# A change to a kernel

A Trainium2 kernel in raw Bass. Each change is traced through the code before it is run; then its result is given, and at the end why.

## The inputs

From the reference program:

~~~python
kernel_name = 'mk_conv_seq_d2_conv_nhwc512_r4_d6e3ec'
~~~

The reference program's inputs, by name, type and shape:

~~~text
x: float32 [8, 32, 32, 128]
L0_conv_ln_scale: float32 [128]
L0_conv_ln_bias: float32 [128]
L0_conv_w_qkv: float32 [128, 384]
L0_conv_b_qkv: float32 [384]
L0_conv_w_out: float32 [128, 128]
L0_conv_b_out: float32 [128]
L1_conv_Win: float32 [128, 128]
L1_conv_b_in: float32 [128]
L1_conv_Wq: float32 [128, 128]
L1_conv_Wk: float32 [128, 128]
L1_conv_Wv: float32 [128, 128]
L1_conv_g1: float32 [128]
L1_conv_be1: float32 [128]
L1_conv_g2: float32 [128]
L1_conv_be2: float32 [128]
L1_conv_Wf1: float32 [128, 256]
L1_conv_bf1: float32 [256]
L1_conv_Wf2: float32 [256, 128]
L1_conv_bf2: float32 [128]
L1_conv_Wout: float32 [128, 128]
L1_conv_bout: float32 [128]
~~~

## The kernel

This version passes the check below. Parts that the changes do not touch are left out, as marked.

~~~python
import concourse.bass as bass
from concourse import mybir
from contextlib import ExitStack
P = 128
IMAGES, SIDE, C = 8, 32, 128
T = SIDE * SIDE
TILES = T // P
HALF = 512
HEADS, HD = 8, 16
PAIRS = HEADS // 2
PARTS = 3
MROW = PARTS * HD
STEPS = PAIRS * TILES
POOL = 4
GRID = SIDE // POOL
POS = GRID * GRID
TOPK = 16
FF = 2 * C
SCALE = HD ** -0.5
SAFE_SQUARES = 60 / SCALE * 2 / 1.02
LN0_EPS, LN1_EPS = 1e-6, 1e-3
RSQRT_MAGIC = float(0x5F3759DF)
AT_LN0, AT_XT, AT_TOKX, AT_XN, AT_Q, AT_K, AT_V = 4, (2, 3), (6, 7), (10, 11), (12, 13), (14, 15), (16, 18)
AT_BOUND, AT_FLAG = (20, 21, 22, 23), 26
AT_AT, AT_TOK, AT_T, AT_Q1, AT_PK, AT_SC, AT_RT, AT_RB = 2, 3, 6, 7, 9, 10, 15, 16
AT_SEL, AT_S2, AT_E2, AT_PT, AT_TOK2, AT_TT2, AT_T2, AT_FF, AT_GELU, AT_OUT = 18, 19, 20, 22, 23, 24, 26, (27, 28), 29, (30, 31)
BEFORE = 17
AFTER = 38
TURNS_0 = PAIRS - 1 + BEFORE
TURNS = PAIRS + BEFORE
KQ_TURN = 10 + sum(TILES * j + 1 <= AT_K[1] for j in range(1, PAIRS))
V_TURN = 12 + sum(TILES * j + 1 <= AT_V[1] for j in range(1, PAIRS))
BEFORE_STEPS = 21
AFTER_STEPS = 43
FIRST_STEPS = 21
def two_layers(nc, x, ln_scale, ln_bias, w_qkv, b_qkv, w_out, b_out, Win, b_in, Wq, Wk, Wv, g1, be1, g2, be2,
               Wf1, bf1, Wf2, bf2, Wout, bout, out):
    fp32, f32r, bf16, i32 = mybir.dt.float32, mybir.dt.float32r, mybir.dt.bfloat16, mybir.dt.int32
    ALU = mybir.AluOpType
    ACT = mybir.ActivationFunctionType
    AX = mybir.AxisListType
# ... lines 42 to 44 left out
    with ExitStack() as ctx:
        def sb(name, shape, dt=fp32):
            return ctx.enter_context(nc.sbuf_tensor(name, shape, dt))
        def sem(name):
            return ctx.enter_context(nc.semaphore(name))
        wqkv_s, wo_s, win_s = sb("wqkv_s", [P, 3 * C]), sb("wo_s", [P, C]), sb("win_s", [P, C])
        wq1_s, wkv1_s, wf1_s = sb("wq1_s", [P, C]), sb("wkv1_s", [P, 2 * C]), sb("wf1_s", [P, FF])
        wf2_s, wout_s = sb("wf2_s", [P, 2, C]), sb("wout_s", [P, C])
        cols = sb("cols", [P, 12])
        LNS, LNB, BQ, BK, G1, BE1, G2, BE2, BO, BF2 = (cols[:, i:i + 1] for i in (0, 1, 2, 3, 4, 5, 6, 7, 10, 11))
        rows = sb("rows", [P, 3, C])
# ... lines 56 to 61 left out
        head_mask = sb("head_mask", [P, HEADS])
        below = sb("below", [POS, POS])
        iota_i, iota_f = sb("iota_i", [POS, TOPK], i32), sb("iota_f", [POS, TOPK])
        ones_row, ones_col = sb("ones_row", [1, POS]), sb("ones_col", [P, 1])
        k_ones = sb("k_ones", [1, T])
        X, xn, xT, xnT = sb("X", [P, TILES, C]), sb("xn", [P, TILES, C]), sb("xT", [P, T]), sb("xnT", [P, T])
        squares, head_mask_b = sb("squares", [P, 2, T], bf16), sb("head_mask_b", [P, HEADS], bf16)
        peak, above, flag = sb("peak", [HEADS, 8]), sb("above", [P, 1]), sb("flag", [1, 1], i32)
        no_maximum = sb("no_maximum", [1, T])
        st0, ln0 = sb("st0", [P, TILES, 6]), sb("ln0", [P, 8, TILES])
        tokx_new, tokx = sb("tokx_new", [P, TILES, C]), sb("tokx", [P, TILES, C])
        qh, ql, kh, kl = (sb(n, [P, T], f32r) for n in ("qh", "ql", "kh", "kl"))
        v_new = sb("v_new", [P, TILES, C])
        Qs = sb("Qs", [P, PAIRS, T], f32r)
        Ks = sb("Ks", [P, HEADS, T], f32r)
        Va = sb("Va", [P, TILES, HEADS, 32])
        Pr = sb("Pr", [P, 2, 2, T])
        mx, mneg = sb("mx", [P, HEADS * TILES]), sb("mneg", [HEADS * TILES, P], f32r)
        Ot, rden = sb("Ot", [P, HALF]), sb("rden", [P, 16])
        attn, attnT = sb("attn", [P, TILES, C]), sb("attnT", [P, T])
        tok, that, tT, q1T = sb("tok", [P, TILES, C]), sb("that", [P, TILES, C]), sb("tT", [P, T]), sb("q1T", [P, T])
        st1, ln1 = sb("st1", [P, TILES, 6]), sb("ln1", [P, 8, TILES])
        pooled, pkT, pkv = sb("pooled", [P, POS]), sb("pkT", [P, POS]), sb("pkv", [POS, 2 * C])
        bd_all = sb("bd_all", [P, HEADS, POS])
        r8, r1, rrow, red = sb("r8", [P, 8]), sb("r1", [P, 1]), sb("rrow", [1, P]), sb("red", [1, POS])
        rB, rsel, rcol = sb("rB", [POS, POS]), sb("rsel", [POS, POS]), sb("rcol", [POS, 1])
        rgt, rank, hot = sb("rgt", [POS, POS]), sb("rank", [POS, 1]), sb("hot", [POS, HEADS, TOPK])
        bd_k, bd_v = sb("bd_k", [P, HEADS, TOPK]), sb("bd_v", [P, HEADS, HD])
        m2, den2 = sb("m2", [P, TILES * HEADS]), sb("den2", [P, TILES * HEADS])
        E2, E2T = sb("E2", [P, TILES * HEADS, TOPK]), sb("E2T", [P, T])
        tok2, tok2T = sb("tok2", [P, TILES, C]), sb("tok2T", [P, T])
        hT, Y = sb("hT", [P, 2, T]), sb("Y", [P, TILES, C])
        S = ctx.enter_context(nc.psum_tensor("S", [P, 2, T], fp32))
        O = ctx.enter_context(nc.psum_tensor("O", [P, HALF], fp32))
        A = ctx.enter_context(nc.psum_tensor("A", [P, HALF], fp32))
        BC = [ctx.enter_context(nc.psum_tensor(f"BC{i}", [P, HALF], fp32)) for i in range(2)]
# ... lines 98 to 101 left out
        consts = sem("consts")
# ... lines 103 to 107 left out
        b_drained = [sem("b_drained"), sem("c_drained")]
# ... lines 109 to 115 left out
        stack_in = [sem(f"stack_in{j}") for j in range(PAIRS)]
        mrow_in = sem("mrow_in")
        max_filled, max_drained, mneg_ready, max_turned = sem("max_filled"), sem("max_drained"), sem("mneg_ready"), sem("max_turned")
        scores_ready, probs_ready, pv_done, o_copied = sem("scores_ready"), sem("probs_ready"), sem("pv_done"), sem("o_copied")
        e2_exp, e2_ready, gelu_ready = sem("e2_exp"), sem("e2_ready"), sem("gelu_ready")
        pooled_ready, hot_ready = sem("pooled_ready"), sem("hot_ready")
        out_done = sem("out_done")
        sp_passed, pool_passed, pe_passed, dve_passed = sem("sp_passed"), sem("pool_passed"), sem("pe_passed"), sem("dve_passed")
        STACK_DMAS = 2 * (2 * PARTS + 1)
        MAX_TILES = HEADS * TILES
        QKV_DMAS, WEIGHT_DMAS = 5, 19
        FIRST_ACT, FIRST_DVE = 4, 13
        FIRST = [A, O, BC[0], BC[1], S[:, 0, 0:HALF], S[:, 0, HALF:T], S[:, 1, 0:HALF], S[:, 1, HALF:T]]
        def next_turn(turns):
            turns[1] += 1
            return turns[0] + turns[1]
        def half(t, h):
            return t[:, h * HALF:(h + 1) * HALF]
        def tiles4(t, h):
            return t[:, 4 * h:4 * h + 4, :]
        def flat4(t, h):
            return tiles4(t, h).rearrange("p a c -> p (a c)")
        def wait_for_flag(eng, base):
            if isinstance(base, int) and base == 0:
                eng.wait_ge(first_dve, FIRST_DVE)
            else:
                eng.wait_ge(a_drained, base)
        block = ctx.enter_context(nc.Block())
        @block.sync
        def _(sp):
            def load_x(n, xt_drained, turns):
                if not (isinstance(n, int) and n == 0):
                    sp.wait_ge(xn_ready, n)
                    sp.wait_ge(xt_drained, turns)
                src = x_v[n] if isinstance(n, int) else x_v[bass.ds(n, 1)].rearrange("o p t c -> (o p) t c")
                sp.dma_start(X[:, :, :], src).then_inc(x_in, 16)
            def stack(n, j, k_drained, turns):
                sp.wait_ge(k_drained, turns)
                if not (isinstance(n, int) and n == 0):
                    sp.wait_ge(scores_ready, 2 * STEPS * (n - 1) + 2 * TILES * (j + 1))
                for a in range(2):
                    r = HD * (2 * j + a)
                    for part, (q, k) in enumerate(((qh, kh), (qh, kl), (ql, kh))):
                        d = 64 * a + HD * part
                        sp.dma_start(Qs[d:d + HD, j, :].bitcast(fp32), q[r:r + HD, :].bitcast(fp32)).then_inc(stack_in[j], 16)
                        sp.dma_start(Ks[d:d + HD, 2 * j + a, :].bitcast(fp32), k[r:r + HD, :].bitcast(fp32)).then_inc(stack_in[j], 16)
                    d = 64 * a + MROW
                    sp.dma_start(Qs[d:d + 1, j, :].bitcast(fp32), no_maximum[:, :]).then_inc(stack_in[j], 16)
            def row_maximum(n):
                sp.wait_ge(mneg_ready, n + 1)
                for h in range(HEADS):
                    r = 64 * (h % 2) + MROW
                    sp.dma_start(Qs[r:r + 1, h // 2, :].rearrange("o (t q) -> o t q", t=TILES).bitcast(fp32),
                                 mneg[h * TILES:(h + 1) * TILES, :].bitcast(fp32)).then_inc(mrow_in, 16)
            def store(n):
                sp.wait_ge(b_drained[1], (n + 1) * (AFTER // 2))
                dst = out_v[n] if isinstance(n, int) else out_v[bass.ds(n, 1)].rearrange("o p t c -> (o p) t c")
                sp.dma_start(dst, Y[:, :, :]).then_inc(out_done, 16)
            col = lambda v, s: v[s:s + C].rearrange("(p o) -> p o", o=1)
            load_x(0, None, 0)
            for dst, src in ((LNS, col(ln_scale, 0)), (LNB, col(ln_bias, 0)), (wqkv_s[:, :], w_qkv), (BQ, col(b_qkv, 0)),
                             (BK, col(b_qkv, C))):
                sp.dma_start(dst, src).then_inc(qkv_in, 16)
            for dst, src in ((rows[:, 0, :], b_qkv[2 * C:3 * C].partition_broadcast(P)), (wo_s[:, :], w_out),
                             (win_s[:, :], Win), (wout_s[:, :], Wout),
                             (wf2_s[:, :, :], Wf2.rearrange("(a p) c -> p a c", a=2)), (BO, col(b_out, 0)), (BF2, col(bf2, 0)),
                             (rows[:, 1, :], b_in.partition_broadcast(P)), (rows[:, 2, :], bout.partition_broadcast(P)),
                             (wq1_s[:, :], Wq), (wkv1_s[:, 0:C], Wk), (wkv1_s[:, C:2 * C], Wv), (wf1_s[:, :], Wf1),
                             (G1, col(g1, 0)), (BE1, col(be1, 0)), (G2, col(g2, 0)), (BE2, col(be2, 0)),
                             (cols[:, 8:9], col(bf1, 0)), (cols[:, 9:10], col(bf1, C))):
                sp.dma_start(dst, src).then_inc(weights_in, 16)
            sp.wait_ge(consts, 9)
            sp.wait_ge(vsetup, 1)
            for h in range(HEADS):
                r = 64 * (h % 2) + MROW
                sp.dma_start(Ks[r:r + 1, h, :].bitcast(fp32), k_ones[:, :]).then_inc(stack_in[h // 2], 16)
            load_x(1, first_act, 2)
            for j in range(PAIRS):
                stack(0, j, first_dve, 4)
            def image(n, base, first=False, last=False, load=True):
                wait_for_flag(sp, base)
                sp.sem_inc(sp_passed, 1)
                with sp.If(sp.value_load(flag[0:1, 0:1], min_val=0, max_val=HEADS) > 0):
                    row_maximum(n)
                with sp.Else():
                    sp.sem_inc(mrow_in, 16 * HEADS)
                k_turn = base + (0 if first else 1) + KQ_TURN
                if load and not last:
                    load_x(n + 2, a_drained, base + (0 if first else 1) + 2)
                if not last:
                    for j in range(PAIRS - 1):
                        stack(n + 1, j, a_drained, k_turn)
                if not first:
                    store(n - 1)
                if not last:
                    stack(n + 1, PAIRS - 1, a_drained, k_turn)
            image(0, 0, first=True)
            with sp.Fori(1, IMAGES - 2) as n:
                image(n, TURNS_0 + (n - 1) * TURNS)
            image(IMAGES - 2, TURNS_0 + (IMAGES - 3) * TURNS, load=False)
            image(IMAGES - 1, TURNS_0 + (IMAGES - 2) * TURNS, last=True)
            store(IMAGES - 1)
            sp.wait_ge(out_done, 16 * IMAGES)
        @block.gpsimd
        def _(pool):
            def wait(signal, value):
                pool.wait_ge(signal, value)
                pool.sem_inc(pool_passed, 1)
            def step(n, ins):
                ins.then_inc(consts, 1)
                pool.wait_ge(consts, n)
            step(1, pool.memset(ident[:, :], 0.0))
            step(2, pool.affine_select(out=ident[:, :], in_=ident[:, :], compare_op=ALU.not_equal, fill=1.0, base=0,
# ... lines 229 to 234 left out
            step(6, pool.memset(below[:, :], 1.0))
            step(7, pool.affine_select(out=below[:, :], in_=below[:, :], compare_op=ALU.is_gt, fill=0.0, base=0,
                                       pattern=[[-1, POS]], channel_multiplier=1))
            step(8, pool.iota(iota_i[:, :], pattern=[[1, TOPK]], base=0, channel_multiplier=0))
            pool.memset(Ks[:, :, :].bitcast(fp32), 0.0)
            step(9, pool.memset(Qs[:, :, :].bitcast(fp32), 0.0))
            step(10, pool.memset(Va[:, :, :, :], 1.0))
            def normalise(dst, src, ln, ready, need, done):
                wait(ready, need)
                for t in range(TILES):
                    ins = pool.tensor_scalar(dst[:, t, :], src[:, t, :], ln[:, 0, t:t + 1], ln[:, 1, t:t + 1],
                                             ALU.subtract, ALU.mult)
                ins.then_inc(done, 1)
            def place_v(n, j, v_drained, turns):
                wait(v_drained, turns)
                if not (isinstance(n, int) and n == 0):
                    wait(pv_done, STEPS * (n - 1) + TILES * (j + 1))
                pool.tensor_copy(Va[:, :, 2 * j:2 * j + 2, 0:HD],
                                 v_new[:, :, 2 * HD * j:2 * HD * (j + 1)].rearrange("p t (h d) -> p t h d", h=2))\
                    .then_inc(va_ready, 1)
            def square(n, k_turn):
                wait(a_drained, k_turn)
                for i, part in enumerate((qh, kh)):
                    ins = pool.tensor_tensor(squares[:, i, :], part[:, :].bitcast(fp32), part[:, :].bitcast(fp32), ALU.mult)
                ins.then_inc(squares_ready, 1)
            for j in range(PAIRS):
                place_v(0, j, first_dve, 6)
            def image(n, base, first=False, last=False):
                v_turn = base + (0 if first else 1) + V_TURN
                if not first:
                    place_v(n, PAIRS - 1, a_drained, base)
                    wait(b_drained[1], (n - 1) * (AFTER // 2) + 2)
                if first:
                    wait(first_dve, FIRST_DVE)
                else:
                    wait(a_drained, base)
                pool.tensor_copy(tokx[:, :, :], tokx_new[:, :, :]).then_inc(tokx_moved, 1)
                if not last:
                    normalise(xn, X, ln0, ln0_ready, n + 2, xn_ready)
                    square(n + 1, v_turn - V_TURN + KQ_TURN)
                    place_v(n + 1, 0, a_drained, v_turn)
                    place_v(n + 1, 1, a_drained, v_turn)
                    place_v(n + 1, 2, a_drained, v_turn)
            image(0, 0, first=True)
            with pool.Fori(1, IMAGES - 1) as n:
                image(n, TURNS_0 + (n - 1) * TURNS)
            image(IMAGES - 1, TURNS_0 + (IMAGES - 2) * TURNS, last=True)
        @block.tensor
        def _(pe):
            def b_turn(n, k):
                b, before = k % 2, n * (AFTER // 2) + k // 2
                if not (isinstance(before, int) and before == 0):
                    pe.wait_ge(b_drained[b], before)
                return BC[b], b_filled[b]
            def b_ready(n, k):
                pe.wait_ge(b_drained[k % 2], n * (AFTER // 2) + k // 2 + 1)
            def a_turn(turns):
                k = next_turn(turns)
                if not (isinstance(k, int) and k == 1):
                    pe.wait_ge(a_drained, k - 1)
# ... lines 295 to 350 left out
            def scores(n, s, a):
                j, kb = s // TILES, s % TILES
                before = 2 * STEPS * n + 2 * s + a - 1
                if not (isinstance(before, int) and before <= 0):
                    pe.wait_ge(probs_ready, before)
                if kb == 0 and a == 0:
                    pe.wait_ge(stack_in[j], 32 + 16 * STACK_DMAS * (n + 1))
                for c in range(2):
                    mm = pe.matmul(S[:, a, c * HALF:(c + 1) * HALF], Ks[:, 2 * j + a, kb * P:(kb + 1) * P],
                                   Qs[:, j, c * HALF:(c + 1) * HALF], start=True, stop=True)
                mm.then_inc(scores_ready, 1)
# ... lines 362 to 374 left out
            def turn_o(n, j, turns):
                pe.wait_ge(o_copied, PAIRS * n + j + 1)
                a_turn(turns)
                for t in range(4):
                    mm = pe.transpose(A[:, t * P:(t + 1) * P], Ot[:, t * P:(t + 1) * P], ident[:, :])
                mm.then_inc(a_filled, 1)
            def turn4(bank, filled, src, h):
                for t in range(4):
                    mm = pe.transpose(bank[:, t * P:(t + 1) * P], src[:, 4 * h + t, :], ident[:, :])
                mm.then_inc(filled, 1)
            def by_token(bank, filled, pairs, h):
                for t in range(4):
                    c = (4 * h + t) * P
                    for i, (lhs, w) in enumerate(pairs):
                        mm = pe.matmul(bank[:, t * P:(t + 1) * P], lhs[:, c:c + P], w, start=(i == 0),
                                       stop=(i == len(pairs) - 1))
                mm.then_inc(filled, 1)
            def after_tasks(n, s, attn_turn):
# ... lines 393 to 404 left out
                if s == AT_Q1:
                    for h in range(2):
                        b_ready(n, 4 + h)
                        bank, filled = b_turn(n, 6 + h)
                        pe.matmul(bank[:, :], wq1_s[:, :], half(tT, h), start=True, stop=True).then_inc(filled, 1)
                if s == AT_PK:
                    pe.wait_ge(pooled_ready, n + 1)
                    bank, filled = b_turn(n, 8)
                    pe.matmul(bank[:, 0:POS], wkv1_s[:, 0:C], pooled[:, :], start=True, stop=True).then_inc(filled, 1)
                    bank, filled = b_turn(n, 9)
                    pe.matmul(bank[0:POS, 0:2 * C], pooled[:, :], wkv1_s[:, :], start=True, stop=True).then_inc(filled, 1)
                if AT_SC <= s < AT_SC + PAIRS:
                    j = s - AT_SC
                    if j == 0:
                        b_ready(n, 8)
                        b_ready(n, 6)
                        b_ready(n, 7)
                    for h in range(2):
                        bank, filled = b_turn(n, 10 + 2 * j + h)
                        pe.matmul(bank[:, :], bd_all[:, 2 * j:2 * j + 2, :].rearrange("p a b -> p (a b)"), half(q1T, h),
                                  start=True, stop=True).then_inc(filled, 1)
                if s == AT_RT:
                    b_ready(n, 17)
                    bank, filled = b_turn(n, 18)
                    pe.sem_inc(pe_passed, 1)
                    pe.transpose(bank[0:1, 0:P], r1[:, :], ident[:, :]).then_inc(filled, 1)
                if s == AT_RB:
                    b_ready(n, 18)
                    bank, filled = b_turn(n, 19)
                    pe.matmul(bank[0:POS, 0:POS], ones_row[:, :], red[:, :], start=True, stop=True).then_inc(filled, 1)
                if s == AT_SEL:
                    pe.wait_ge(hot_ready, n + 1)
                    bank, filled = b_turn(n, 20)
                    pe.matmul(bank[:, 0:TOPK], pkv[:, 0:C], hot[:, 0, :], start=True, stop=True).then_inc(filled, 1)
                    bank, filled = b_turn(n, 21)
                    pe.matmul(bank[:, 0:C], hot[:, :, :].rearrange("p a b -> p (a b)"), pkv[:, C:2 * C],
                              start=True, stop=True).then_inc(filled, 1)
                if s == AT_S2:
                    b_ready(n, 20)
                    for h in range(2):
                        by_token(*b_turn(n, 22 + h), [(q1T, bd_k[:, :, :].rearrange("p a b -> p (a b)"))], h)
                if s == AT_PT:
# ... lines 447 to 485 left out
            def by_token_first(bank, lhs, w, h):
                by_token(bank, first_filled, [(lhs, w)], h)
# ... lines 488 to 523 left out
            def image(n, base, first=False, last=False):
                wait_for_flag(pe, base)
                pe.sem_inc(pe_passed, 1)
                with pe.If(pe.value_load(flag[0:1, 0:1], min_val=0, max_val=HEADS) > 0):
                    row_maxima(n)
                with pe.Else():
                    pe.sem_inc(max_filled, MAX_TILES)
                    pe.sem_inc(max_turned, 1)
                turns = [base, 0]
                for s in range(STEPS):
                    scores(n, s, 0)
                    scores(n, s, 1)
                    if s == 1 and not first:
                        turn_o(n - 1, PAIRS - 1, turns)
                    if s > 1 and s % TILES == 1:
                        turn_o(n, s // TILES - 1, turns)
                    if not last:
                        before_tasks(n + 1, turns, s)
                    if not first:
                        after_tasks(n - 1, s, base + 1)
                    if s > 0:
                        weighted(n, s - 1)
                    elif not first:
                        weighted(n - 1, STEPS - 1)
# ... lines 548 to 557 left out
        def _(act):
            def drain_a(turns):
                k = next_turn(turns)
                act.wait_ge(a_filled, k)
            def drain_b(n, k):
                act.wait_ge(b_filled[k % 2], n * (AFTER // 2) + k // 2 + 1)
                return BC[k % 2], b_drained[k % 2]
            def exps(n, s, a):
                act.wait_ge(scores_ready, 2 * STEPS * n + 2 * s + a + 1)
                used = STEPS * n + s - 1
                if a == 0 and not (isinstance(used, int) and used <= 0):
                    act.wait_ge(pv_done, used)
                act.activation(Pr[:, s % 2, a, :], S[:, a, :], ACT.Exp, scale=SCALE).then_inc(probs_ready, 1)
            def before_tasks(n, turns, s):
                if s in AT_XT:
                    drain_a(turns)
                    act.activation(half(xT, AT_XT.index(s)), A[:, :], ACT.Copy).then_inc(a_drained, 1)
                if s in AT_XN:
                    drain_a(turns)
                    act.activation(half(xnT, AT_XN.index(s)), A[:, :], ACT.Identity, bias=LNB, scale=LNS)\
                        .then_inc(a_drained, 1)
                if s in AT_TOKX + AT_Q + AT_K + AT_V + AT_BOUND + (AT_FLAG,):
                    next_turn(turns)
            def after_tasks(n, s):
                if s in (AT_T, AT_T2):
                    g, be, k0 = (G1, BE1, 4) if s == AT_T else (G2, BE2, 30)
                    for h in range(2):
                        bank, drained = drain_b(n, k0 + h)
                        act.activation(half(tT, h), bank[:, :], ACT.Identity, bias=be, scale=g).then_inc(drained, 1)
                if s in (AT_Q1, AT_PT, AT_TT2):
                    dst, k0 = {AT_Q1: (q1T, 6), AT_PT: (E2T, 24), AT_TT2: (tok2T, 28)}[s]
                    for h in range(2):
                        bank, drained = drain_b(n, k0 + h)
                        act.activation(half(dst, h), bank[:, :], ACT.Copy).then_inc(drained, 1)
                if s == AT_S2:
                    for h in range(2):
                        act.wait_ge(b_drained[h], n * (AFTER // 2) + 12)
                    act.activation(E2[:, :, :], E2[:, :, :], ACT.Exp, scale=SCALE).then_inc(e2_exp, 1)
                if s == AT_GELU:
                    for h in range(2):
# ... lines 598 to 611 left out
            def image(n, base, first=False, last=False):
                turns = [base, 0]
                for s in range(STEPS):
                    exps(n, s, 0)
                    exps(n, s, 1)
                    if (s == 1 and not first) or (s > 1 and s % TILES == 1):
                        next_turn(turns)
                    if not last:
                        before_tasks(n + 1, turns, s)
                    if not first:
                        after_tasks(n - 1, s)
# ... lines 623 to 629 left out
        def _(dve):
            def step(own, ins):
                ins.then_inc(own[0], 1)
                own[2] += 1
                dve.wait_ge(own[0], own[1] + own[2])
            def drain_a(turns):
                dve.wait_ge(a_filled, next_turn(turns))
            def drain_b(n, k):
                dve.wait_ge(b_filled[k % 2], n * (AFTER // 2) + k // 2 + 1)
                return BC[k % 2], b_drained[k % 2]
# ... lines 640 to 662 left out
            def drain_tokx(bank, h):
                return dve.tensor_tensor(tiles4(tokx_new, h), bank[:, :].rearrange("p (t c) -> p t c", t=4),
                                         tok_bias[:, :].unsqueeze(1).to_broadcast([P, 4, C]), ALU.add)
            def drain_qk(own, bank, is_k, h):
                hi, lo, bias = (kh, kl, BK) if is_k else (qh, ql, BQ)
                step(own, dve.tensor_scalar(half(hi, h), bank, bias, None, ALU.add))
                return dve.scalar_tensor_tensor(out=half(lo, h), in0=bank, scalar=bias, in1=half(hi, h).bitcast(fp32),
                                                op0=ALU.add, op1=ALU.subtract)
            def drain_v(bank, h):
                return dve.tensor_tensor(tiles4(v_new, h), bank[:, :].rearrange("p (t c) -> p t c", t=4),
                                         rows[:, 0:1, :].to_broadcast([P, 4, C]), ALU.add)
            def bound(own):
                step(own, dve.tensor_reduce(peak[:, 4:6], peak[:, 0:4].rearrange("h (i c) -> h i c", i=2), AX.X, ALU.max))
                step(own, dve.tensor_tensor(peak[:, 6:7], peak[:, 4:5], peak[:, 5:6], ALU.add))
                step(own, dve.tensor_scalar(above[0:HEADS, :], peak[:, 6:7], SAFE_SQUARES, None, ALU.is_gt))
# ... lines 678 to 711 left out
            def row_maxima(n):
                for t in range(TILES):
                    for h in range(HEADS):
                        k = t * HEADS + h
                        dve.wait_ge(max_filled, MAX_TILES * n + k + 1)
                        dve.tensor_reduce(mx[:, h * TILES + t:h * TILES + t + 1], S[:, k % 2, :], AX.X, ALU.max)\
                            .then_inc(max_drained, 1)
                dve.wait_ge(max_turned, n + 1)
                dve.tensor_scalar(mneg[:, :], S[0:MAX_TILES, 0, 0:P], -1.0, None, ALU.mult).then_inc(mneg_ready, 1)
            def copy_o(n, j):
                dve.wait_ge(pv_done, STEPS * n + TILES * (j + 1))
                dve.tensor_copy(Ot[:, :], O[:, :]).then_inc(o_copied, 1)
            def divide_o(n, j, turns, own):
                drain_a(turns)
                o = A[:, :].rearrange("p (t a c e) -> p t a c e", t=4, a=2, c=2)
                r = rden[:, :].rearrange("p (t a c) -> p t a c", t=4, a=2)
                step(own, dve.reciprocal(rden[:, :].rearrange("p (u o) -> p u o", o=1),
                                        A[:, :].rearrange("p (u e) -> p u e", e=32)[:, :, HD:HD + 1]))
                for c in range(2):
                    ins = dve.tensor_tensor(
                        attn[:, 4 * c:4 * c + 4, 2 * HD * j:2 * HD * (j + 1)].rearrange("p t (a d) -> p t a d", a=2),
                        o[:, :, :, c, 0:HD], r[:, :, :, c:c + 1].to_broadcast([P, 4, 2, HD]), ALU.mult)
                ins.then_inc(a_drained, 1)
            def after_tasks(n, own, s):
# ... lines 736 to 752 left out
                if s == AT_T:
                    for h in range(2):
                        dve.wait_ge(b_drained[h], n * (AFTER // 2) + 3)
                    step(own, dve.tensor_reduce(pooled[:, :].rearrange("p (y x) -> p y x", y=GRID),
                                               tT[:, :].rearrange("p (y a x b) -> p y x a b", y=GRID, a=POOL, x=GRID),
                                               AX.XY, ALU.add))
                    dve.tensor_scalar(pooled[:, :], pooled[:, :], 1.0 / POOL ** 2, None, ALU.mult).then_inc(pooled_ready, 1)
                if s == AT_PK:
                    bank, drained = drain_b(n, 8)
                    step(own, dve.tensor_copy(pkT[:, :], bank[:, 0:POS]))
                    dve.tensor_tensor(bd_all[:, :, :], pkT[:, :].unsqueeze(1).to_broadcast([P, HEADS, POS]),
                                      head_mask[:, :].unsqueeze(2).to_broadcast([P, HEADS, POS]), ALU.mult).then_inc(drained, 1)
                    bank, drained = drain_b(n, 9)
                    dve.tensor_copy(pkv[:, :], bank[0:POS, 0:2 * C]).then_inc(drained, 1)
                if AT_SC <= s < AT_SC + PAIRS:
                    j = s - AT_SC
                    for h in range(2):
                        k = 10 + 2 * j + h
                        bank, drained = drain_b(n, k)
                        ins = dve.tensor_reduce(r8[:, 2 * j + h:2 * j + h + 1], bank[:, :], AX.X, ALU.max)
                        if k < 17:
                            ins.then_inc(drained, 1)
                    if j == PAIRS - 1:
                        step(own, ins)
# ... lines 777 to 802 left out
                if s == AT_S2:
                    G = TILES * HEADS // 2
# ... lines 805 to 811 left out
                if s == AT_E2:
                    G = TILES * HEADS // 2
# ... lines 814 to 836 left out
                if s in AT_OUT:
# ... lines 838 to 841 left out
                    dve.tensor_tensor(tiles4(Y, h), bank[:, :].rearrange("p (t c) -> p t c", t=4),
                                      out_bias[:, :].unsqueeze(1).to_broadcast([P, 4, C]), ALU.add).then_inc(drained, 1)
            dve.memset(ones_row[:, :], 1.0)
            dve.memset(ones_col[:, :], 1.0)
            dve.memset(above[:, :], 0.0)
            dve.memset(no_maximum[:, :], 0.0)
            dve.memset(k_ones[:, :], 1.0).then_inc(vsetup, 1)
            dve.wait_ge(consts, 8)
            dve.tensor_copy(head_mask_b[:, :], head_mask[:, :])
            dve.tensor_copy(iota_f[:, :], iota_i[:, :]).then_inc(vsetup, 1)
            own = [first_steps, 0, 0]
            dve.wait_ge(x_in, 16)
# ... lines 854 to 888 left out
            def image(n, base, first=False, last=False):
                wait_for_flag(dve, base)
                dve.sem_inc(dve_passed, 1)
                with dve.If(dve.value_load(flag[0:1, 0:1], min_val=0, max_val=HEADS) > 0):
                    row_maxima(n)
                with dve.Else():
                    dve.sem_inc(max_drained, MAX_TILES)
                    dve.sem_inc(mneg_ready, 1)
                turns = [base, 0]
                own_b = [before_done, n * BEFORE_STEPS, 0]
                own_a = [after_done, (n - 1) * AFTER_STEPS if not first else 0, 0]
                own_o = [att_done, n * PAIRS - (0 if first else 1), 0]
                for s in range(STEPS):
                    if s == 0 and not first:
                        copy_o(n - 1, PAIRS - 1)
                    if s > 0 and s % TILES == 0:
                        copy_o(n, s // TILES - 1)
                    if s == 1 and not first:
                        divide_o(n - 1, PAIRS - 1, turns, own_o)
                    if s > 1 and s % TILES == 1:
                        divide_o(n, s // TILES - 1, turns, own_o)
                    if not last:
                        before_tasks(n + 1, turns, own_b, s)
                    if not first:
                        after_tasks(n - 1, own_a, s)
                assert last or own_b[2] == BEFORE_STEPS
                assert first or own_a[2] == AFTER_STEPS
# ... lines 916 to 925 left out
_INS = ['x', 'L0_conv_ln_scale', 'L0_conv_ln_bias', 'L0_conv_w_qkv', 'L0_conv_b_qkv', 'L0_conv_w_out', 'L0_conv_b_out',
# ... lines 927 to 929 left out
_OUTS = [((8, 32, 32, 128), 'float32')]
def kernel(**inputs):
# ... lines 932 to 937 left out
    for name in _INS:
        a = _np.ascontiguousarray(inputs[name])
        arrays[f"in_{name}_dram"] = a
        args.append(nc.dram_tensor(f"in_{name}_dram", a.shape, _mybir.dt.from_np(a.dtype), kind="ExternalInput").ap())
    for i, (shape, dtype) in enumerate(_OUTS):
        dt = _mybir.dt.from_np(_np.dtype(dtype))
        args.append(nc.dram_tensor(f"out_{i}_dram", shape, dt, kind="ExternalOutput").ap())
# ... lines 945 to 949 left out
~~~

## The check

Each version is built for the chip and then run in the instruction-level simulator with its race detector on. The run must end, and the outputs must be finite and agree with the reference within bounds. A version can fail by a data race, a semaphore race, a deadlock, NaN or inf, wrong values, a read of memory that it has not written, or a refusal by the build. The simulator fills memory that was never written with NaN and refuses most reads of bytes that still belong to an earlier tile.

## Change 1, to the kernel above

~~~diff
--- before.py
+++ after.py
@@ -9,6 +9,7 @@
 HEADS, HD = 8, 16
 PAIRS = HEADS // 2
 PARTS = 3
+ROWS1 = PARTS * 2 * HD
 MROW = PARTS * HD
 STEPS = PAIRS * TILES
 POOL = 4
@@ -22,7 +23,7 @@
 RSQRT_MAGIC = float(0x5F3759DF)
 AT_LN0, AT_XT, AT_TOKX, AT_XN, AT_Q, AT_K, AT_V = 4, (2, 3), (6, 7), (10, 11), (12, 13), (14, 15), (16, 18)
 AT_BOUND, AT_FLAG = (20, 21, 22, 23), 26
-AT_AT, AT_TOK, AT_T, AT_Q1, AT_PK, AT_SC, AT_RT, AT_RB = 2, 3, 6, 7, 9, 10, 15, 16
+AT_AT, AT_TOK, AT_T, AT_Q1, AT_PK, AT_SC, AT_RT, AT_RB = 2, 3, 6, 7, 9, (12, 13, 14, 14), 15, 16
 AT_SEL, AT_S2, AT_E2, AT_PT, AT_TOK2, AT_TT2, AT_T2, AT_FF, AT_GELU, AT_OUT = 18, 19, 20, 22, 23, 24, 26, (27, 28), 29, (30, 31)
 BEFORE = 17
 AFTER = 38
@@ -31,7 +32,7 @@
 KQ_TURN = 10 + sum(TILES * j + 1 <= AT_K[1] for j in range(1, PAIRS))
 V_TURN = 12 + sum(TILES * j + 1 <= AT_V[1] for j in range(1, PAIRS))
 BEFORE_STEPS = 21
-AFTER_STEPS = 43
+AFTER_STEPS = 44
 FIRST_STEPS = 21
 def two_layers(nc, x, ln_scale, ln_bias, w_qkv, b_qkv, w_out, b_out, Win, b_in, Wq, Wk, Wv, g1, be1, g2, be2,
                Wf1, bf1, Wf2, bf2, Wout, bout, out):
@@ -49,6 +50,7 @@
             return ctx.enter_context(nc.semaphore(name))
         wqkv_s, wo_s, win_s = sb("wqkv_s", [P, 3 * C]), sb("wo_s", [P, C]), sb("win_s", [P, C])
         wq1_s, wkv1_s, wf1_s = sb("wq1_s", [P, C]), sb("wkv1_s", [P, 2 * C]), sb("wf1_s", [P, FF])
+        wk3 = sb("wk3", [P, PAIRS, PARTS, 2 * HD])
         wf2_s, wout_s = sb("wf2_s", [P, 2, C]), sb("wout_s", [P, C])
         cols = sb("cols", [P, 12])
         LNS, LNB, BQ, BK, G1, BE1, G2, BE2, BO, BF2 = (cols[:, i:i + 1] for i in (0, 1, 2, 3, 4, 5, 6, 7, 10, 11))
@@ -63,34 +65,39 @@
         below = sb("below", [POS, POS])
         iota_i, iota_f = sb("iota_i", [POS, TOPK], i32), sb("iota_f", [POS, TOPK])
         ones_row, ones_col = sb("ones_row", [1, POS]), sb("ones_col", [P, 1])
-        k_ones = sb("k_ones", [1, T])
         X, xn, xT, xnT = sb("X", [P, TILES, C]), sb("xn", [P, TILES, C]), sb("xT", [P, T]), sb("xnT", [P, T])
         squares, head_mask_b = sb("squares", [P, 2, T], bf16), sb("head_mask_b", [P, HEADS], bf16)
         peak, above, flag = sb("peak", [HEADS, 8]), sb("above", [P, 1]), sb("flag", [1, 1], i32)
-        no_maximum = sb("no_maximum", [1, T])
         st0, ln0 = sb("st0", [P, TILES, 6]), sb("ln0", [P, 8, TILES])
         tokx_new, tokx = sb("tokx_new", [P, TILES, C]), sb("tokx", [P, TILES, C])
         qh, ql, kh, kl = (sb(n, [P, T], f32r) for n in ("qh", "ql", "kh", "kl"))
         v_new = sb("v_new", [P, TILES, C])
         Qs = sb("Qs", [P, PAIRS, T], f32r)
         Ks = sb("Ks", [P, HEADS, T], f32r)
+        no_maximum = Ks[64:65, 0, :]
         Va = sb("Va", [P, TILES, HEADS, 32])
         Pr = sb("Pr", [P, 2, 2, T])
         mx, mneg = sb("mx", [P, HEADS * TILES]), sb("mneg", [HEADS * TILES, P], f32r)
         Ot, rden = sb("Ot", [P, HALF]), sb("rden", [P, 16])
-        attn, attnT = sb("attn", [P, TILES, C]), sb("attnT", [P, T])
-        tok, that, tT, q1T = sb("tok", [P, TILES, C]), sb("that", [P, TILES, C]), sb("tT", [P, T]), sb("q1T", [P, T])
+        attn = sb("attn", [P, TILES, C])
+        tok, tT, q1T = sb("tok", [P, TILES, C]), sb("tT", [P, T]), sb("q1T", [P, T])
+        hT = sb("hT", [P, 2, T])
         st1, ln1 = sb("st1", [P, TILES, 6]), sb("ln1", [P, 8, TILES])
-        pooled, pkT, pkv = sb("pooled", [P, POS]), sb("pkT", [P, POS]), sb("pkv", [POS, 2 * C])
-        bd_all = sb("bd_all", [P, HEADS, POS])
+        pooled, pkv = sb("pooled", [P, POS]), sb("pkv", [POS, 2 * C])
+        q1h, q1l = sb("q1h", [P, T], f32r), sb("q1l", [P, T], f32r)
+        Q1s = sb("Q1s", [ROWS1, PAIRS, T], f32r)
+        k1h, k1l = sb("k1h", [ROWS1, PAIRS, POS], f32r), sb("k1l", [ROWS1, PAIRS, POS], f32r)
+        K1s = sb("K1s", [ROWS1, PAIRS, 2, POS], f32r)
+        pair_mask = sb("pair_mask", [ROWS1, 2])
         r8, r1, rrow, red = sb("r8", [P, 8]), sb("r1", [P, 1]), sb("rrow", [1, P]), sb("red", [1, POS])
         rB, rsel, rcol = sb("rB", [POS, POS]), sb("rsel", [POS, POS]), sb("rcol", [POS, 1])
         rgt, rank, hot = sb("rgt", [POS, POS]), sb("rank", [POS, 1]), sb("hot", [POS, HEADS, TOPK])
         bd_k, bd_v = sb("bd_k", [P, HEADS, TOPK]), sb("bd_v", [P, HEADS, HD])
         m2, den2 = sb("m2", [P, TILES * HEADS]), sb("den2", [P, TILES * HEADS])
-        E2, E2T = sb("E2", [P, TILES * HEADS, TOPK]), sb("E2T", [P, T])
-        tok2, tok2T = sb("tok2", [P, TILES, C]), sb("tok2T", [P, T])
-        hT, Y = sb("hT", [P, 2, T]), sb("Y", [P, TILES, C])
+        E2, Y = sb("E2", [P, TILES * HEADS, TOPK]), sb("Y", [P, TILES, C])
+        that, attnT = hT[:, 0, :].rearrange("p (t c) -> p t c", t=TILES), hT[:, 1, :]
+        E2T, tok2T, tok2 = attnT, q1T, E2[:, :, :].rearrange("p (t g) k -> p t (g k)", t=TILES)
+        k_ones = Y[0:1, :, :].rearrange("o t c -> o (t c)")
         S = ctx.enter_context(nc.psum_tensor("S", [P, 2, T], fp32))
         O = ctx.enter_context(nc.psum_tensor("O", [P, HALF], fp32))
         A = ctx.enter_context(nc.psum_tensor("A", [P, HALF], fp32))
@@ -118,12 +125,14 @@
         max_filled, max_drained, mneg_ready, max_turned = sem("max_filled"), sem("max_drained"), sem("mneg_ready"), sem("max_turned")
         scores_ready, probs_ready, pv_done, o_copied = sem("scores_ready"), sem("probs_ready"), sem("pv_done"), sem("o_copied")
         e2_exp, e2_ready, gelu_ready = sem("e2_exp"), sem("e2_ready"), sem("gelu_ready")
+        q1l_ready, q1_stacked = sem("q1l_ready"), sem("q1_stacked")
         pooled_ready, hot_ready = sem("pooled_ready"), sem("hot_ready")
         out_done = sem("out_done")
         sp_passed, pool_passed, pe_passed, dve_passed = sem("sp_passed"), sem("pool_passed"), sem("pe_passed"), sem("dve_passed")
         STACK_DMAS = 2 * (2 * PARTS + 1)
         MAX_TILES = HEADS * TILES
-        QKV_DMAS, WEIGHT_DMAS = 5, 19
+        QKV_DMAS, WEIGHT_DMAS = 5, 19 + PARTS
+        STACK1_DMAS = PAIRS * PARTS
         FIRST_ACT, FIRST_DVE = 4, 13
         FIRST = [A, O, BC[0], BC[1], S[:, 0, 0:HALF], S[:, 0, HALF:T], S[:, 1, 0:HALF], S[:, 1, HALF:T]]
         def next_turn(turns):
@@ -160,13 +169,24 @@
                         sp.dma_start(Qs[d:d + HD, j, :].bitcast(fp32), q[r:r + HD, :].bitcast(fp32)).then_inc(stack_in[j], 16)
                         sp.dma_start(Ks[d:d + HD, 2 * j + a, :].bitcast(fp32), k[r:r + HD, :].bitcast(fp32)).then_inc(stack_in[j], 16)
                     d = 64 * a + MROW
-                    sp.dma_start(Qs[d:d + 1, j, :].bitcast(fp32), no_maximum[:, :]).then_inc(stack_in[j], 16)
+                    sp.dma_start(Qs[d:d + 1, j, :].bitcast(fp32), no_maximum.bitcast(fp32)).then_inc(stack_in[j], 16)
             def row_maximum(n):
                 sp.wait_ge(mneg_ready, n + 1)
                 for h in range(HEADS):
                     r = 64 * (h % 2) + MROW
                     sp.dma_start(Qs[r:r + 1, h // 2, :].rearrange("o (t q) -> o t q", t=TILES).bitcast(fp32),
                                  mneg[h * TILES:(h + 1) * TILES, :].bitcast(fp32)).then_inc(mrow_in, 16)
+            def stack1(n):
+                for part, q in enumerate((q1h, q1h, q1l)):
+                    if part == 0:
+                        for h in range(2):
+                            sp.wait_ge(b_drained[h], n * (AFTER // 2) + 4)
+                    if part == 2:
+                        sp.wait_ge(q1l_ready, n + 1)
+                    for j in range(PAIRS):
+                        r = 2 * HD * j
+                        sp.dma_start(Q1s[2 * HD * part:2 * HD * (part + 1), j, :].bitcast(fp32), q[r:r + 2 * HD, :].bitcast(fp32))\
+                            .then_inc(q1_stacked, 16)
             def store(n):
                 sp.wait_ge(b_drained[1], (n + 1) * (AFTER // 2))
                 dst = out_v[n] if isinstance(n, int) else out_v[bass.ds(n, 1)].rearrange("o p t c -> (o p) t c")
@@ -182,9 +202,10 @@
                              (rows[:, 1, :], b_in.partition_broadcast(P)), (rows[:, 2, :], bout.partition_broadcast(P)),
                              (wq1_s[:, :], Wq), (wkv1_s[:, 0:C], Wk), (wkv1_s[:, C:2 * C], Wv), (wf1_s[:, :], Wf1),
                              (G1, col(g1, 0)), (BE1, col(be1, 0)), (G2, col(g2, 0)), (BE2, col(be2, 0)),
-                             (cols[:, 8:9], col(bf1, 0)), (cols[:, 9:10], col(bf1, C))):
+                             (cols[:, 8:9], col(bf1, 0)), (cols[:, 9:10], col(bf1, C)))\
+                    + tuple((wk3[:, :, i, :], Wk.rearrange("c (j e) -> c j e", j=PAIRS)) for i in range(PARTS)):
                 sp.dma_start(dst, src).then_inc(weights_in, 16)
-            sp.wait_ge(consts, 9)
+            sp.wait_ge(consts, 12)
             sp.wait_ge(vsetup, 1)
             for h in range(HEADS):
                 r = 64 * (h % 2) + MROW
@@ -202,6 +223,8 @@
                 k_turn = base + (0 if first else 1) + KQ_TURN
                 if load and not last:
                     load_x(n + 2, a_drained, base + (0 if first else 1) + 2)
+                if not first:
+                    stack1(n - 1)
                 if not last:
                     for j in range(PAIRS - 1):
                         stack(n + 1, j, a_drained, k_turn)
@@ -214,6 +237,7 @@
                 image(n, TURNS_0 + (n - 1) * TURNS)
             image(IMAGES - 2, TURNS_0 + (IMAGES - 3) * TURNS, load=False)
             image(IMAGES - 1, TURNS_0 + (IMAGES - 2) * TURNS, last=True)
+            stack1(IMAGES - 1)
             store(IMAGES - 1)
             sp.wait_ge(out_done, 16 * IMAGES)
         @block.gpsimd
@@ -235,10 +259,12 @@
             step(6, pool.memset(below[:, :], 1.0))
             step(7, pool.affine_select(out=below[:, :], in_=below[:, :], compare_op=ALU.is_gt, fill=0.0, base=0,
                                        pattern=[[-1, POS]], channel_multiplier=1))
-            step(8, pool.iota(iota_i[:, :], pattern=[[1, TOPK]], base=0, channel_multiplier=0))
+            for i in range(PARTS):
+                step(8 + i, pool.tensor_copy(pair_mask[2 * HD * i:2 * HD * (i + 1), :], head_mask[0:2 * HD, 0:2]))
+            step(11, pool.iota(iota_i[:, :], pattern=[[1, TOPK]], base=0, channel_multiplier=0))
             pool.memset(Ks[:, :, :].bitcast(fp32), 0.0)
-            step(9, pool.memset(Qs[:, :, :].bitcast(fp32), 0.0))
-            step(10, pool.memset(Va[:, :, :, :], 1.0))
+            step(12, pool.memset(Qs[:, :, :].bitcast(fp32), 0.0))
+            step(13, pool.memset(Va[:, :, :, :], 1.0))
             def normalise(dst, src, ln, ready, need, done):
                 wait(ready, need)
                 for t in range(TILES):
@@ -257,6 +283,12 @@
                 for i, part in enumerate((qh, kh)):
                     ins = pool.tensor_tensor(squares[:, i, :], part[:, :].bitcast(fp32), part[:, :].bitcast(fp32), ALU.mult)
                 ins.then_inc(squares_ready, 1)
+            def q1_rest(n):
+                wait(b_drained[0], n * (AFTER // 2) + 4)
+                wait(b_drained[1], n * (AFTER // 2) + 4)
+                if not (isinstance(n, int) and n == 0):
+                    wait(q1_stacked, 16 * STACK1_DMAS * n)
+                pool.tensor_tensor(q1l[:, :], q1T[:, :], q1h[:, :].bitcast(fp32), ALU.subtract).then_inc(q1l_ready, 1)
             for j in range(PAIRS):
                 place_v(0, j, first_dve, 6)
             def image(n, base, first=False, last=False):
@@ -271,6 +303,9 @@
                 pool.tensor_copy(tokx[:, :, :], tokx_new[:, :, :]).then_inc(tokx_moved, 1)
                 if not last:
                     normalise(xn, X, ln0, ln0_ready, n + 2, xn_ready)
+                if not first:
+                    q1_rest(n - 1)
+                if not last:
                     square(n + 1, v_turn - V_TURN + KQ_TURN)
                     place_v(n + 1, 0, a_drained, v_turn)
                     place_v(n + 1, 1, a_drained, v_turn)
@@ -279,6 +314,7 @@
             with pool.Fori(1, IMAGES - 1) as n:
                 image(n, TURNS_0 + (n - 1) * TURNS)
             image(IMAGES - 1, TURNS_0 + (IMAGES - 2) * TURNS, last=True)
+            q1_rest(IMAGES - 1)
         @block.tensor
         def _(pe):
             def b_turn(n, k):
@@ -410,18 +446,21 @@
                 if s == AT_PK:
                     pe.wait_ge(pooled_ready, n + 1)
                     bank, filled = b_turn(n, 8)
-                    pe.matmul(bank[:, 0:POS], wkv1_s[:, 0:C], pooled[:, :], start=True, stop=True).then_inc(filled, 1)
+                    for j in range(PAIRS):
+                        mm = pe.matmul(bank[0:ROWS1, j * POS:(j + 1) * POS], wk3[:, j, :, :].rearrange("p a b -> p (a b)"),
+                                       pooled[:, :], start=True, stop=True)
+                    mm.then_inc(filled, 1)
                     bank, filled = b_turn(n, 9)
                     pe.matmul(bank[0:POS, 0:2 * C], pooled[:, :], wkv1_s[:, :], start=True, stop=True).then_inc(filled, 1)
-                if AT_SC <= s < AT_SC + PAIRS:
-                    j = s - AT_SC
+                for j in range(PAIRS):
+                    if s != AT_SC[j]:
+                        continue
                     if j == 0:
                         b_ready(n, 8)
-                        b_ready(n, 6)
-                        b_ready(n, 7)
+                        pe.wait_ge(q1_stacked, 16 * STACK1_DMAS * (n + 1))
                     for h in range(2):
                         bank, filled = b_turn(n, 10 + 2 * j + h)
-                        pe.matmul(bank[:, :], bd_all[:, 2 * j:2 * j + 2, :].rearrange("p a b -> p (a b)"), half(q1T, h),
+                        pe.matmul(bank[:, :], K1s[:, j, :, :].rearrange("p a b -> p (a b)"), half(Q1s[:, j, :], h),
                                   start=True, stop=True).then_inc(filled, 1)
                 if s == AT_RT:
                     b_ready(n, 17)
@@ -440,6 +479,8 @@
                     pe.matmul(bank[:, 0:C], hot[:, :, :].rearrange("p a b -> p (a b)"), pkv[:, C:2 * C],
                               start=True, stop=True).then_inc(filled, 1)
                 if s == AT_S2:
+                    b_ready(n, 6)
+                    b_ready(n, 7)
                     b_ready(n, 20)
                     for h in range(2):
                         by_token(*b_turn(n, 22 + h), [(q1T, bd_k[:, :, :].rearrange("p a b -> p (a b)"))], h)
@@ -584,8 +625,15 @@
                     for h in range(2):
                         bank, drained = drain_b(n, k0 + h)
                         act.activation(half(tT, h), bank[:, :], ACT.Identity, bias=be, scale=g).then_inc(drained, 1)
-                if s in (AT_Q1, AT_PT, AT_TT2):
-                    dst, k0 = {AT_Q1: (q1T, 6), AT_PT: (E2T, 24), AT_TT2: (tok2T, 28)}[s]
+                if s == AT_Q1:
+                    if not (isinstance(n, int) and n == 0):
+                        act.wait_ge(q1_stacked, 16 * STACK1_DMAS * n)
+                    for h in range(2):
+                        bank, drained = drain_b(n, 6 + h)
+                        act.activation(half(q1T, h), bank[:, :], ACT.Copy)
+                        act.activation(half(q1h, h), bank[:, :], ACT.Copy).then_inc(drained, 1)
+                if s in (AT_PT, AT_TT2):
+                    dst, k0 = {AT_PT: (E2T, 24), AT_TT2: (tok2T, 28)}[s]
                     for h in range(2):
                         bank, drained = drain_b(n, k0 + h)
                         act.activation(half(dst, h), bank[:, :], ACT.Copy).then_inc(drained, 1)
@@ -759,13 +807,22 @@
                     dve.tensor_scalar(pooled[:, :], pooled[:, :], 1.0 / POOL ** 2, None, ALU.mult).then_inc(pooled_ready, 1)
                 if s == AT_PK:
                     bank, drained = drain_b(n, 8)
-                    step(own, dve.tensor_copy(pkT[:, :], bank[:, 0:POS]))
-                    dve.tensor_tensor(bd_all[:, :, :], pkT[:, :].unsqueeze(1).to_broadcast([P, HEADS, POS]),
-                                      head_mask[:, :].unsqueeze(2).to_broadcast([P, HEADS, POS]), ALU.mult).then_inc(drained, 1)
+                    keys = bank[0:ROWS1, 0:PAIRS * POS].rearrange("p (j k) -> p j k", j=PAIRS)
+                    def place(rows1, part):
+                        for a in range(2):
+                            ins = dve.tensor_scalar(K1s[rows1, :, a, :], part[rows1, :, :].bitcast(fp32),
+                                                    pair_mask[rows1, a:a + 1], None, ALU.mult)
+                        return ins
+                    low = slice(2 * HD, 4 * HD)
+                    step(own, dve.tensor_copy(k1h[:, :, :], keys))
+                    dve.tensor_tensor(k1l[low, :, :], keys[low, :, :], k1h[low, :, :].bitcast(fp32), ALU.subtract)
+                    step(own, place(slice(0, ROWS1), k1h))
+                    place(low, k1l).then_inc(drained, 1)
                     bank, drained = drain_b(n, 9)
                     dve.tensor_copy(pkv[:, :], bank[0:POS, 0:2 * C]).then_inc(drained, 1)
-                if AT_SC <= s < AT_SC + PAIRS:
-                    j = s - AT_SC
+                for j in range(PAIRS):
+                    if s != AT_SC[j]:
+                        continue
                     for h in range(2):
                         k = 10 + 2 * j + h
                         bank, drained = drain_b(n, k)
@@ -844,9 +901,8 @@
             dve.memset(ones_row[:, :], 1.0)
             dve.memset(ones_col[:, :], 1.0)
             dve.memset(above[:, :], 0.0)
-            dve.memset(no_maximum[:, :], 0.0)
             dve.memset(k_ones[:, :], 1.0).then_inc(vsetup, 1)
-            dve.wait_ge(consts, 8)
+            dve.wait_ge(consts, 11)
             dve.tensor_copy(head_mask_b[:, :], head_mask[:, :])
             dve.tensor_copy(iota_f[:, :], iota_i[:, :]).then_inc(vsetup, 1)
             own = [first_steps, 0, 0]
~~~

### Trace

1. Hunks in order.
   - Constants: ROWS1 = 3·2·16 = 96, AT_SC becomes (12, 13, 14, 14), AFTER_STEPS 43→44.
   - New SBUF: wk3, q1h, q1l, Q1s, k1h, k1l, K1s, pair_mask.
   - Aliases: no_maximum = Ks row 64 of head 0; that and attnT = halves of hT; E2T = attnT; tok2T = q1T; tok2 = E2; k_ones = Y row 0. bd_all and pkT go.
   - Semaphores q1l_ready and q1_stacked; WEIGHT_DMAS 22; STACK1_DMAS 12.
   - SP: stack1, three wk3 loads, consts wait 12. Pool: three pair_mask copies, consts renumbered, q1_rest.
   - PE: key matmuls on wk3, scores on K1s and Q1s, waits moved. ACT: q1T and q1h both written. DVE: place, a new score loop, consts wait 11.

2. Space. Removed per partition: k_ones, no_maximum, attnT, that, E2T, tok2, tok2T at 4096 each = 28672, plus pkT 256 and bd_all 2048 = 30976 bytes. Added: wk3 1536, q1h and q1l 8192, Q1s 16384, k1h and k1l 2048, K1s 2048, pair_mask 8 = 30216. The footprint shrinks.

3. Set-up. Pool's steps are now 8, 9, 10 (masks), 11 (iota), 12 (Qs, behind the Ks memset), 13 (Va). DVE's `dve.wait_ge(consts, 11)` covers iota and pair_mask; SP's `consts, 12` covers both memsets. Each mask copy reads `head_mask[0:2 * HD, 0:2]` and writes at partition 0, 32 or 64. The Trainium skill's GPSIMD page warns that consecutive Pool instructions do not synchronise its cores; each copy sits in `step`, which waits for the previous one. Waits on consts in unprinted lines cannot be checked.

4. Is no_maximum always zero? Head 0 has a = 0, so stacking writes Ks partitions 0..47 and the ones row lands at 48. Partition 64 of head 0 keeps its memset zero, and every DMA reading it comes after consts 12. Dropping the old DVE memset leaves no missing producer.

5. k_ones in Y. DVE sets row 0 to 1.0 and raises vsetup; SP waits for that, then copies it eight times into `Ks`, raising stack_in. The first real write of Y is for image 0 at s = 30 of image 1, from a bank PE fills then. PE has by that point passed `stack_in[j], 32 + ...` for all four j, so the eight reads have landed.

6. Weights. The loaded tuples are the old 19 plus three, matching WEIGHT_DMAS = 22. `wk3[:, :, i, :]` is [128, 4, 32], the shape of Wk split by j. The stationary operand for pair j is 128 × 96, giving `bank[0:ROWS1, j*64:(j+1)*64]`: 256 of 512 columns. Could four `start=True` matmuls in one bank erase each other? The skill's PSUM page says first_mm clears bits over the bank but leaves data; columns are disjoint and nothing accumulates, so all four results remain.

7. DVE at AT_PK. k1h is copied and waited for. k1l over `low` = 32..64 then subtracts k1h from keys: one PSUM input and one SBUF input, both starting at 32. place over 0..96 with k1h is waited for, and place over `low` with k1l overwrites the middle block. Is k1l complete before the last read? It precedes the two place operations on DVE's strict FIFO, and the wait is on the second of those; this also satisfies the skill's Vector page warning that a same-engine read after write needs a semaphore. Rows become kh, kl, kh, opposite q1h, q1h, q1l: products hh, hl, lh. Mask column a keeps rows with (row mod 32)//16 = a, which selects head 2j+a. Steps: one became two, so 44 is right.

8. ACT and q1. At AT_Q1 turns 6 and 7 each get q1T then q1h, with drained on the later write. q1_rest and stack1 wait b_drained at 19n + 4: turn 6 is bank 0's fourth, turn 7 bank 1's fourth. Correct for n = 0 (4), n = 3 (61) and n = 7 (137).

9. Reuse across images. ACT waits `q1_stacked` ≥ 192n before rewriting q1h. That total includes part 2, which waited for q1l_ready, so Pool's reads of q1T and q1h are done as well. Pool waits the same total before rewriting q1l. Can the total be reached early? Image n's DMAs cannot start before ACT's wait for 192n passes, so only the earlier set counts. Q1s is rewritten only after turns 6 and 7 of the new image, which PE fills after the old score matmuls. K1s is rewritten after DVE has seen the old score banks filled.

10. Is PE's wait at s = 12 a cycle? It needs 192(n+1). SP reaches stack1 after load_x, which needs xn_ready and the XT turns at s = 2, 3. Pool normalises after ln0 at about s = 4, then runs q1_rest, placed before `square`, whose K turn comes at s = 14, 15. ACT's turn 6, 7 drains belong to s = 7. Nothing waited for is issued at s ≥ 12. Had q1_rest followed square, PE would have stuck; it does not. For the last image, SP and Pool both append the call for IMAGES-1, SP before store.

11. Double use of s = 14. PE issues turns 14, 15, then turn 16 waits for DVE to drain 14. DVE at s = 14 first drains the K turn, which PE's before_tasks issued earlier in the same s, then drains 14, 15, 16, 17. No later PE work is required. RT at s = 15 still follows turn 17. The tail of the DVE score block is unprinted, but its indentation still sits inside the new `for`.

12. attnT / E2T / hT. attnT is read by PE around s = 3; E2T is written after PT's transposes fill (s = 22); hT after FF fills (s = 27, 28), behind TOK2's reads. Next image's attnT needs a bank PE fills after its OUT matmuls. `that` is read by the T and T2 transposes, both ahead of FF. Exact writers in after_tasks and layer_norm are partly left out; the dependences run through PE's program order.

13. tok2T on q1T: S2 reads q1T at s = 19, tok2T is written at 24 from a later fill, and q1_rest's read finished before PE passed s = 12. tok2 on E2: PT's transposes read E2 before TOK2's bank is filled, and the next E2 write is at s = 19 of the following image. The view "p (t g) k -> p t (g k)" gives 8 tiles of 128. PE's removed b_ready(6) and b_ready(7) reappear at S2, where q1T is really read.

14. Forecast. No printed access lacks an order or a writer. Numerically only the low×low product is lost, the same split layer 0 uses. The riskiest access is stack1's fill of Q1s while q1h, q1l and q1T are reused; it is closed by `pe.wait_ge(q1_stacked, 16 * STACK1_DMAS * (n + 1))` and ACT's matching wait. Remaining doubt lies in unprinted users of the aliased buffers and in near ties of the top-k ranking. The version is expected to pass.

Verdict before the run: it passes the check (chance of passing: 82 in 100).

### Result

The version passed the check.

## Why change 1 passed

A near version failed with a data race:

~~~text
RaceCondition: Serialization hazard (Pool instruction with Q7 core 2 writing SBUF partitions 32-47 then Pool instruction with Q7 core 0 writing SBUF partitions 32-47): the earlier instruction is Pool instruction #13 and engine Pool is only synchronized with Pool instructions through #12 when the current instruction issues; two Q7 cores both reading, or both writing, the same 16 SBUF partitions at the same time can corrupt data and hang the Pool engine (seen on trn2 hardware). Make the Pool engine wait for the earlier instruction's completion before it issues the current one.
Earlier instruction:
[cut]
~~~

From that version to this one:

~~~diff
--- before.py
+++ after.py
@@ -206,5 +206,5 @@
                     + tuple((wk3[:, :, i, :], Wk.rearrange("c (j e) -> c j e", j=PAIRS)) for i in range(PARTS)):
                 sp.dma_start(dst, src).then_inc(weights_in, 16)
-            sp.wait_ge(consts, 9)
+            sp.wait_ge(consts, 12)
             sp.wait_ge(vsetup, 1)
             for h in range(HEADS):
@@ -260,11 +260,10 @@
             step(7, pool.affine_select(out=below[:, :], in_=below[:, :], compare_op=ALU.is_gt, fill=0.0, base=0,
                                        pattern=[[-1, POS]], channel_multiplier=1))
-            pool.tensor_copy(pair_mask[:, :], head_mask[0:ROWS1, 0:2])
-            for r in (2 * HD, 4 * HD):
-                pool.tensor_copy(pair_mask[r:r + 2 * HD, :], head_mask[0:2 * HD, 0:2])
-            step(8, pool.iota(iota_i[:, :], pattern=[[1, TOPK]], base=0, channel_multiplier=0))
+            for i in range(PARTS):
+                step(8 + i, pool.tensor_copy(pair_mask[2 * HD * i:2 * HD * (i + 1), :], head_mask[0:2 * HD, 0:2]))
+            step(11, pool.iota(iota_i[:, :], pattern=[[1, TOPK]], base=0, channel_multiplier=0))
             pool.memset(Ks[:, :, :].bitcast(fp32), 0.0)
-            step(9, pool.memset(Qs[:, :, :].bitcast(fp32), 0.0))
-            step(10, pool.memset(Va[:, :, :, :], 1.0))
+            step(12, pool.memset(Qs[:, :, :].bitcast(fp32), 0.0))
+            step(13, pool.memset(Va[:, :, :, :], 1.0))
             def normalise(dst, src, ln, ready, need, done):
                 wait(ready, need)
@@ -904,5 +903,5 @@
             dve.memset(above[:, :], 0.0)
             dve.memset(k_ones[:, :], 1.0).then_inc(vsetup, 1)
-            dve.wait_ge(consts, 8)
+            dve.wait_ge(consts, 11)
             dve.tensor_copy(head_mask_b[:, :], head_mask[:, :])
             dve.tensor_copy(iota_f[:, :], iota_i[:, :]).then_inc(vsetup, 1)
~~~

The place most easily broken was the build of `pair_mask` on Pool. The near version issued `pool.tensor_copy(pair_mask[:, :], head_mask[0:ROWS1, 0:2])`, then copies starting at `r` = 32 and 64, all without a wait.

Cores are counted from the operand's start partition. In the 96-row copy, core 2 writes partitions 32-47; in the copy starting at 32, core 0 writes them. The message names exactly those cores and partitions. That Pool instruction #13 is the 96-row copy is likely, since the message was cut. By the same count, the copy at 64 would meet core 4's share (not run).

This version writes three disjoint blocks, each as `step(8 + i, ...)`, whose `pool.wait_ge(consts, n)` holds Pool until that copy has completed. The last wait also separates the copy at 64, where core 0 writes 64-79, from the later full-height memset of `Ks`, where core 4 does.

The deciding rule comes from the message: Pool must wait when two Q7 cores write the same 16 partitions. The GPSIMD page supplies the reason, that consecutive Pool instructions are no barrier between cores. The renumbered waits, `consts, 12` on SP and `consts, 11` on DVE, keep their old meaning.

On a chip. No chip run of this version is shown, and a pass in the simulator leaves that open.

The trace in hindsight. The forecast was right. Step 3 decided it: it applied the GPSIMD warning to the three copies and found each inside `step`. It did not name the write-against-write overlap or count cores from the start partition, and step 14 placed the greatest risk at `Q1s` instead. The counts hold on recount: 30976 bytes removed against 30216 added, 12 DMAs or 192 per image, and b_drained at 4, 61 and 137. Steps 11, 12 and 13 leaned partly on left-out lines of `before_tasks`, `after_tasks` and `layer_norm`. The pass settles, for the simulator and these inputs, the doubts about aliased buffers and top-k near ties.

To carry over. When Pool compute instructions with different start partitions are added back to back, count the Q7 cores from each operand's start, and check for a completion wait wherever two cores touch the same 16 partitions.
